# Moving the vector engine's expert-weight copies one tile further ahead in the expert loop

A Trainium2 kernel in raw Bass, reviewed for correctness before it was run.

## The reference

~~~python
import numpy as np
import jax
import jax.numpy as jnp
def _softmax(x, axis=-1):
    return jax.nn.softmax(x, axis=axis)
def _gelu(x):
    return jax.nn.gelu(x, approximate=True)
def _silu(x):
    return jax.nn.silu(x)
def _sigmoid(x):
    return jax.nn.sigmoid(x)
def _layernorm(x, axis=-1, eps=1e-05):
    m = jnp.mean(x, axis=axis, keepdims=True)
    v = jnp.var(x, axis=axis, keepdims=True)
    return (x - m) / jnp.sqrt(v + eps)
def _scatter_add(tgt, idx, src, axis=0):
    return tgt.at[idx].add(src)
def _segment_sum(src, seg, n):
    return jax.ops.segment_sum(src, seg, n)
kernel_name = 'mk_decoder_preln_d1_seqx_r4_f554ef'
def setup_inputs(seed: int=0):
    np.random.seed(seed)
    _w = jnp.asarray
    def _rec_inputs():
        import jax
        import jax.numpy as jnp
        _rk = jax.random.key(seed)
        x = 0.0002417 + 0.9998 * jax.random.normal(jax.random.fold_in(_rk, 1), (4, 1024, 256), jnp.float32)
        _lenS = 1024 - jax.random.randint(jax.random.fold_in(_rk, 7), (4,), 0, max(1, 1024 // 4) + 1, jnp.int32)
        _lenS2 = 77 - jax.random.randint(jax.random.fold_in(_rk, 8), (4,), 0, max(1, 77 // 4) + 1, jnp.int32)
        _ctx_1024P = jax.random.normal(jax.random.fold_in(_rk, 11), (4, 16, 256), jnp.float32)
        _ctx_1024c = jax.random.dirichlet(jax.random.fold_in(_rk, 511), 0.3 * jnp.ones((16,), jnp.float32), (4, 77))
        _ctx_1024t = jnp.einsum('bsk,bkd->bsd', _ctx_1024c, _ctx_1024P)
        _ctx_1024t = _ctx_1024t * jax.lax.rsqrt(jnp.mean(jnp.square(_ctx_1024t)) + 1e-12) * 0.953939
        ctx_1024 = 7.22013e-05 + 1.00017 * (_ctx_1024t + 0.3 * jax.random.normal(jax.random.fold_in(_rk, 611), (4, 77, 256), jnp.float32))
        _validS = jnp.arange(1024)[None, :] < _lenS[:, None]
        _validS2 = jnp.arange(77)[None, :] < _lenS2[:, None]
        _causal = jnp.tril(jnp.ones((1024, 1024), dtype=bool))
        mask_Bx1xS2_bf1 = jnp.ones((4, 1, 77), dtype=bool)
        return (x, ctx_1024, mask_Bx1xS2_bf1)
    x, ctx_1024, mask_Bx1xS2_bf1 = _rec_inputs()
    def _L0_attn_setup():
        import jax, jax.numpy as jnp
        import numpy as np
        DIM = 256
        DIM_HEAD = 128
        HEADS = 8
        DIM_INNER = DIM_HEAD * HEADS
        key = jax.random.key(seed)
        k_x, k_qkv, k_out = jax.random.split(key, 3)
        x = jax.random.normal(k_x, (2, 512, DIM), dtype=jnp.float32)
        gamma = jnp.ones((DIM,), dtype=jnp.float32)
        w_qkv = jax.random.uniform(k_qkv, (DIM_INNER * 3, DIM), dtype=jnp.float32, minval=-1.0, maxval=1.0) / np.sqrt(DIM)
        w_out = jax.random.uniform(k_out, (DIM, DIM_INNER), dtype=jnp.float32, minval=-1.0, maxval=1.0) / np.sqrt(DIM_INNER)
        return {'x': x, 'gamma': gamma, 'w_qkv': w_qkv, 'w_out': w_out}
    _L0_attn_all = _L0_attn_setup()
    _L0_attn_in = {k: v for k, v in _L0_attn_all.items() if k in ('gamma', 'w_qkv', 'w_out')}
    del _L0_attn_all
    def _L0_xattn_setup():
        import jax, jax.numpy as jnp
        import numpy as np
        H = 16
        D = 256
        HD = D // H
        key = jax.random.key(seed)
        ks = jax.random.split(key, 12)
        B, S = (4, 512)
        scale = 1.0 / np.sqrt(D)
        inp = {'k': jax.random.normal(ks[0], (B, S, D), jnp.float32), 'v': jax.random.normal(ks[1], (B, S, D), jnp.float32), 'q': jax.random.normal(ks[2], (B, S, D), jnp.float32), 'mask': jnp.ones((B, 1, S), dtype=bool), 'Wk': jax.random.normal(ks[3], (D, D), jnp.float32) * scale, 'bk': jax.random.normal(ks[4], (D,), jnp.float32) * 0.01, 'Wv': jax.random.normal(ks[5], (D, D), jnp.float32) * scale, 'bv': jax.random.normal(ks[6], (D,), jnp.float32) * 0.01, 'Wq': jax.random.normal(ks[7], (D, D), jnp.float32) * scale, 'bq': jax.random.normal(ks[8], (D,), jnp.float32) * 0.01, 'Wo': jax.random.normal(ks[9], (D, D), jnp.float32) * scale, 'bo': jax.random.normal(ks[10], (D,), jnp.float32) * 0.01}
        return inp
    _L0_xattn_all = _L0_xattn_setup()
    _L0_xattn_in = {k: v for k, v in _L0_xattn_all.items() if k in ('Wk', 'bk', 'Wv', 'bv', 'Wq', 'bq', 'Wo', 'bo')}
    del _L0_xattn_all
    def _L0_ffn_setup():
        import jax, jax.numpy as jnp
        import numpy as np
        D_MODEL = 256
        N_HEADS = 16
        HEAD_DIM = D_MODEL // N_HEADS
        KV_LATENT = 128
        N_EXPERTS = 4
        D_HIDDEN = 4 * D_MODEL
        B, T = (2, 256)
        def rmsnorm(x, w, eps=1e-06):
            return w * (x * jax.lax.rsqrt(jnp.mean(x * x, axis=-1, keepdims=True) + eps))
        def layernorm(x, g, b, eps=1e-05):
            mu = jnp.mean(x, axis=-1, keepdims=True)
            var = jnp.mean((x - mu) ** 2, axis=-1, keepdims=True)
            return (x - mu) * jax.lax.rsqrt(var + eps) * g + b
        def apply_rope(x):
            t, d = (x.shape[2], x.shape[3])
            half = d // 2
            pos = jnp.arange(t, dtype=x.dtype)[:, None]
            inv_freq = 1.0 / 10000.0 ** (jnp.arange(half, dtype=x.dtype) / half)
            ang = pos * inv_freq[None, :]
            sin, cos = (jnp.sin(ang), jnp.cos(ang))
            x1, x2 = (x[..., :half], x[..., half:])
            return jnp.concatenate([x1 * cos - x2 * sin, x1 * sin + x2 * cos], axis=-1)
        def mla_attention(x, Wq, Wdkv, Wuk, Wuv, Wo, ln_g, ln_b):
            b, t, _ = x.shape
            q = (x @ Wq.T).reshape(b, t, N_HEADS, HEAD_DIM).transpose(0, 2, 1, 3)
            latent = layernorm(x @ Wdkv.T, ln_g, ln_b)
            k = (latent @ Wuk.T).reshape(b, t, N_HEADS, HEAD_DIM).transpose(0, 2, 1, 3)
            v = (latent @ Wuv.T).reshape(b, t, N_HEADS, HEAD_DIM).transpose(0, 2, 1, 3)
            q = apply_rope(q)
            k = apply_rope(k)
            scores = jnp.einsum('bhqd,bhkd->bhqk', q, k) / np.sqrt(HEAD_DIM)
            causal = jnp.tril(jnp.ones((t, t), dtype=bool))
            scores = jnp.where(causal, scores, -jnp.inf)
            attn = jax.nn.softmax(scores, axis=-1)
            out = jnp.einsum('bhqk,bhkd->bhqd', attn, v).transpose(0, 2, 1, 3).reshape(b, t, D_MODEL)
            return out @ Wo.T
        def moe(x, gate_w, gate_b, W1, b1, W2, b2):
            logits = x @ gate_w.T + gate_b
            top = jnp.argmax(logits, axis=-1)
            onehot = jax.nn.one_hot(top, N_EXPERTS, dtype=x.dtype)
            h = jax.nn.relu(jnp.einsum('btd,ehd->bteh', x, W1) + b1)
            y = jnp.einsum('bteh,edh->bted', h, W2) + b2
            return jnp.einsum('bted,bte->btd', y, onehot)
        key = jax.random.key(seed)
        ks = jax.random.split(key, 16)
        s = lambda fan_in: 1.0 / np.sqrt(fan_in)
        return {'x': jax.random.normal(ks[0], (B, T, D_MODEL), jnp.float32), 'norm1_w': jnp.ones((D_MODEL,), jnp.float32), 'norm2_w': jnp.ones((D_MODEL,), jnp.float32), 'Wq': jax.random.normal(ks[1], (D_MODEL, D_MODEL), jnp.float32) * s(D_MODEL), 'Wdkv': jax.random.normal(ks[2], (KV_LATENT, D_MODEL), jnp.float32) * s(D_MODEL), 'Wuk': jax.random.normal(ks[3], (D_MODEL, KV_LATENT), jnp.float32) * s(KV_LATENT), 'Wuv': jax.random.normal(ks[4], (D_MODEL, KV_LATENT), jnp.float32) * s(KV_LATENT), 'Wo': jax.random.normal(ks[5], (D_MODEL, D_MODEL), jnp.float32) * s(D_MODEL), 'ln_g': jnp.ones((KV_LATENT,), jnp.float32), 'ln_b': jnp.zeros((KV_LATENT,), jnp.float32), 'gate_w': jax.random.normal(ks[6], (N_EXPERTS, D_MODEL), jnp.float32) * s(D_MODEL), 'gate_b': jnp.zeros((N_EXPERTS,), jnp.float32), 'W1': jax.random.normal(ks[7], (N_EXPERTS, D_HIDDEN, D_MODEL), jnp.float32) * s(D_MODEL), 'b1': jnp.zeros((N_EXPERTS, D_HIDDEN), jnp.float32), 'W2': jax.random.normal(ks[8], (N_EXPERTS, D_MODEL, D_HIDDEN), jnp.float32) * s(D_HIDDEN), 'b2': jnp.zeros((N_EXPERTS, D_MODEL), jnp.float32)}
    _L0_ffn_all = _L0_ffn_setup()
    _L0_ffn_in = {k: v for k, v in _L0_ffn_all.items() if k in ('norm1_w', 'norm2_w', 'Wq', 'Wdkv', 'Wuk', 'Wuv', 'Wo', 'ln_g', 'ln_b', 'gate_w', 'gate_b', 'W1', 'b1', 'W2', 'b2')}
    del _L0_ffn_all
    return {'x': x, 'ctx_1024': ctx_1024, 'mask_Bx1xS2_bf1': mask_Bx1xS2_bf1, 'L0_attn_gamma': _L0_attn_in['gamma'], 'L0_attn_w_qkv': _L0_attn_in['w_qkv'], 'L0_attn_w_out': _L0_attn_in['w_out'], 'L0_xattn_Wk': _L0_xattn_in['Wk'], 'L0_xattn_bk': _L0_xattn_in['bk'], 'L0_xattn_Wv': _L0_xattn_in['Wv'], 'L0_xattn_bv': _L0_xattn_in['bv'], 'L0_xattn_Wq': _L0_xattn_in['Wq'], 'L0_xattn_bq': _L0_xattn_in['bq'], 'L0_xattn_Wo': _L0_xattn_in['Wo'], 'L0_xattn_bo': _L0_xattn_in['bo'], 'L0_ffn_norm1_w': _L0_ffn_in['norm1_w'], 'L0_ffn_norm2_w': _L0_ffn_in['norm2_w'], 'L0_ffn_Wq': _L0_ffn_in['Wq'], 'L0_ffn_Wdkv': _L0_ffn_in['Wdkv'], 'L0_ffn_Wuk': _L0_ffn_in['Wuk'], 'L0_ffn_Wuv': _L0_ffn_in['Wuv'], 'L0_ffn_Wo': _L0_ffn_in['Wo'], 'L0_ffn_ln_g': _L0_ffn_in['ln_g'], 'L0_ffn_ln_b': _L0_ffn_in['ln_b'], 'L0_ffn_gate_w': _L0_ffn_in['gate_w'], 'L0_ffn_gate_b': _L0_ffn_in['gate_b'], 'L0_ffn_W1': _L0_ffn_in['W1'], 'L0_ffn_b1': _L0_ffn_in['b1'], 'L0_ffn_W2': _L0_ffn_in['W2'], 'L0_ffn_b2': _L0_ffn_in['b2']}
def reference(x, ctx_1024, mask_Bx1xS2_bf1, L0_attn_gamma, L0_attn_w_qkv, L0_attn_w_out, L0_xattn_Wk, L0_xattn_bk, L0_xattn_Wv, L0_xattn_bv, L0_xattn_Wq, L0_xattn_bq, L0_xattn_Wo, L0_xattn_bo, L0_ffn_norm1_w, L0_ffn_norm2_w, L0_ffn_Wq, L0_ffn_Wdkv, L0_ffn_Wuk, L0_ffn_Wuv, L0_ffn_Wo, L0_ffn_ln_g, L0_ffn_ln_b, L0_ffn_gate_w, L0_ffn_gate_b, L0_ffn_W1, L0_ffn_b1, L0_ffn_W2, L0_ffn_b2):
    import jax
    import jax.numpy as jnp
    def _L0_attn_ref(x, gamma, w_qkv, w_out):
        import jax, jax.numpy as jnp
        import numpy as np
        DIM = 256
        DIM_HEAD = 128
        HEADS = 8
        DIM_INNER = DIM_HEAD * HEADS
        scale_norm = DIM ** 0.5
        scale_attn = DIM_HEAD ** (-0.5)
        l2 = jnp.sqrt(jnp.sum(x * x, axis=-1, keepdims=True))
        xn = x / jnp.maximum(l2, 1e-12) * scale_norm * gamma
        qkv = jnp.einsum('bnc,fc->bnf', xn, w_qkv)
        b, n, _ = qkv.shape
        qkv = qkv.reshape(b, n, 3, HEADS, DIM_HEAD)
        q, k, v = (qkv[:, :, 0], qkv[:, :, 1], qkv[:, :, 2])
        q = q * scale_attn
        sim = jnp.einsum('bihd,bjhd->bhij', q, k)
        causal_mask = jnp.triu(jnp.ones((n, n), dtype=bool), k=1)
        neg = -jnp.finfo(sim.dtype).max
        sim = jnp.where(causal_mask, neg, sim)
        attn = jax.nn.softmax(sim, axis=-1)
        out = jnp.einsum('bhij,bjhd->bihd', attn, v)
        out = out.reshape(b, n, DIM_INNER)
        return jnp.einsum('bnf,cf->bnc', out, w_out)
    def _L0_xattn_ref(k, v, q, mask, Wk, bk, Wv, bv, Wq, bq, Wo, bo):
        import jax, jax.numpy as jnp
        import numpy as np
        H = 16
        D = 256
        HD = D // H
        B, Sq, _ = q.shape
        Sk = k.shape[1]
        kh = (k @ Wk.T + bk).reshape(B, Sk, H, HD).transpose(0, 2, 1, 3)
        vh = (v @ Wv.T + bv).reshape(B, Sk, H, HD).transpose(0, 2, 1, 3)
        qh = (q @ Wq.T + bq).reshape(B, Sq, H, HD).transpose(0, 2, 1, 3)
        qh = qh / jnp.sqrt(jnp.asarray(HD, qh.dtype))
        scores = jnp.einsum('bhqd,bhkd->bhqk', qh, kh)
        scores = jnp.where(mask[:, None, :, :], scores, jnp.asarray(-jnp.inf, scores.dtype))
        attn = jax.nn.softmax(scores, axis=-1)
        ctx = jnp.einsum('bhqk,bhkd->bhqd', attn, vh)
        ctx = ctx.transpose(0, 2, 1, 3).reshape(B, Sq, H * HD)
        out = ctx @ Wo.T + bo
        return out
    def _L0_ffn_ref(x, norm1_w, norm2_w, Wq, Wdkv, Wuk, Wuv, Wo, ln_g, ln_b, gate_w, gate_b, W1, b1, W2, b2):
        import jax, jax.numpy as jnp
        import numpy as np
        D_MODEL = 256
        N_HEADS = 16
        HEAD_DIM = D_MODEL // N_HEADS
        KV_LATENT = 128
        N_EXPERTS = 4
        D_HIDDEN = 4 * D_MODEL
        B, T = (2, 256)
        def rmsnorm(x, w, eps=1e-06):
            return w * (x * jax.lax.rsqrt(jnp.mean(x * x, axis=-1, keepdims=True) + eps))
        def layernorm(x, g, b, eps=1e-05):
            mu = jnp.mean(x, axis=-1, keepdims=True)
            var = jnp.mean((x - mu) ** 2, axis=-1, keepdims=True)
            return (x - mu) * jax.lax.rsqrt(var + eps) * g + b
        def apply_rope(x):
            t, d = (x.shape[2], x.shape[3])
            half = d // 2
            pos = jnp.arange(t, dtype=x.dtype)[:, None]
            inv_freq = 1.0 / 10000.0 ** (jnp.arange(half, dtype=x.dtype) / half)
            ang = pos * inv_freq[None, :]
            sin, cos = (jnp.sin(ang), jnp.cos(ang))
            x1, x2 = (x[..., :half], x[..., half:])
            return jnp.concatenate([x1 * cos - x2 * sin, x1 * sin + x2 * cos], axis=-1)
        def mla_attention(x, Wq, Wdkv, Wuk, Wuv, Wo, ln_g, ln_b):
            b, t, _ = x.shape
            q = (x @ Wq.T).reshape(b, t, N_HEADS, HEAD_DIM).transpose(0, 2, 1, 3)
            latent = layernorm(x @ Wdkv.T, ln_g, ln_b)
            k = (latent @ Wuk.T).reshape(b, t, N_HEADS, HEAD_DIM).transpose(0, 2, 1, 3)
            v = (latent @ Wuv.T).reshape(b, t, N_HEADS, HEAD_DIM).transpose(0, 2, 1, 3)
            q = apply_rope(q)
            k = apply_rope(k)
            scores = jnp.einsum('bhqd,bhkd->bhqk', q, k) / np.sqrt(HEAD_DIM)
            causal = jnp.tril(jnp.ones((t, t), dtype=bool))
            scores = jnp.where(causal, scores, -jnp.inf)
            attn = jax.nn.softmax(scores, axis=-1)
            out = jnp.einsum('bhqk,bhkd->bhqd', attn, v).transpose(0, 2, 1, 3).reshape(b, t, D_MODEL)
            return out @ Wo.T
        def moe(x, gate_w, gate_b, W1, b1, W2, b2):
            logits = x @ gate_w.T + gate_b
            top = jnp.argmax(logits, axis=-1)
            onehot = jax.nn.one_hot(top, N_EXPERTS, dtype=x.dtype)
            h = jax.nn.relu(jnp.einsum('btd,ehd->bteh', x, W1) + b1)
            y = jnp.einsum('bteh,edh->bted', h, W2) + b2
            return jnp.einsum('bted,bte->btd', y, onehot)
        x = x + mla_attention(rmsnorm(x, norm1_w), Wq, Wdkv, Wuk, Wuv, Wo, ln_g, ln_b)
        x = x + moe(rmsnorm(x, norm2_w), gate_w, gate_b, W1, b1, W2, b2)
        return x
    x = x + _L0_attn_ref(_layernorm(x, axis=-1), L0_attn_gamma, L0_attn_w_qkv, L0_attn_w_out)
    x = x + _L0_xattn_ref(ctx_1024, ctx_1024, _layernorm(x, axis=-1), mask_Bx1xS2_bf1, L0_xattn_Wk, L0_xattn_bk, L0_xattn_Wv, L0_xattn_bv, L0_xattn_Wq, L0_xattn_bq, L0_xattn_Wo, L0_xattn_bo)
    x = x + _L0_ffn_ref(_layernorm(x, axis=-1), L0_ffn_norm1_w, L0_ffn_norm2_w, L0_ffn_Wq, L0_ffn_Wdkv, L0_ffn_Wuk, L0_ffn_Wuv, L0_ffn_Wo, L0_ffn_ln_g, L0_ffn_ln_b, L0_ffn_gate_w, L0_ffn_gate_b, L0_ffn_W1, L0_ffn_b1, L0_ffn_W2, L0_ffn_b2)
    return x
_drawn_inputs = setup_inputs
def setup_inputs(seed=0):
    import zlib
    import numpy as np
    out = dict(_drawn_inputs(seed))
    spreads = {'L0_attn_gamma': (1.0, 0.2),
     'L0_ffn_norm1_w': (1.0, 0.2),
     'L0_ffn_norm2_w': (1.0, 0.2),
     'L0_ffn_ln_g': (1.0, 0.2),
     'L0_ffn_ln_b': (0.0, 0.1),
     'L0_ffn_gate_b': (0.0, 0.1),
     'L0_ffn_b1': (0.0, 0.268),
     'L0_ffn_b2': (0.0, 0.1)}
    factors = {'L0_xattn_bk': 8.0, 'L0_xattn_bq': 4.776}
    for name, (base, spread) in spreads.items():
        noise = np.random.default_rng([zlib.crc32(name.encode()), seed]).standard_normal(out[name].shape)
        drawn = base * np.exp(spread * noise) if base else spread * noise
        out[name] = jnp.asarray(drawn.astype(out[name].dtype))
    for name, factor in factors.items():
        out[name] = (out[name] * factor).astype(out[name].dtype)
    return out
~~~

## The kernel before

This version passed the check below.

Parts that the change does not touch are left out, as marked.

~~~python
from contextlib import ExitStack
import numpy as np
import concourse.bass as bass
from concourse import mybir
F32 = mybir.dt.float32
BF16 = mybir.dt.bfloat16
I32 = mybir.dt.int32
U32 = mybir.dt.uint32
U8 = mybir.dt.uint8
U16 = mybir.dt.uint16
ALU = mybir.AluOpType
ACT = mybir.ActivationFunctionType
AX = mybir.AxisListType
P = 128
BATCH, T, D = 4, 1024, 256
NT = T // P
KT = D // P
BANK = 512
HEADS, HD = 8, 128
XHEADS, XHD, CTX = 16, 16, 77
MHEADS, MHD, LAT = 16, 16, 128
GROUP = 4
NG = MHEADS // GROUP
SLOT = 32
EXPERTS, HID = 4, 1024
ROW_TILES = BATCH * NT
MOE_TILES = ROW_TILES + EXPERTS - 1
HK = HID // P
MASKED = -3.0e38
LIST = BATCH * T + P
SLOTS = 4
assert MOE_TILES % 2 == 1
TRI = [P * t * (t + 1) // 2 for t in range(NT + 1)]
TURN_SELF, TURN_CROSS, TURN_CROSS_OUT, TURN_LATENT, TURN_NEXT, TURN_LATENT_OUT, TURN_GATE = range(7)
TURNS = 6
PROJ_SELF, PROJ_CROSS, PROJ_LATENT = range(3)
PROJS = 3
NORM_SELF, NORM_CROSS, NORM_LATENT, NORM_KV, NORM_NEXT, NORM_GATE = range(6)
NORMS = 5
HALF = NT // 2
def norm_count(b, use, half):
    return b * (2 * NORMS) + 2 * use + half + 1
MAX_CHUNKS = [(j, t, c) for j in range(GROUP) for t in range(NT) for c in range(t // 4 + 1)]
FIRST_CHUNKS = sorted(MAX_CHUNKS, key=lambda x: (x[1], x[0], x[2]))
CHUNKS = len(MAX_CHUNKS)
class Count:
    def __init__(self, base=0):
        self.base, self.n = base, 0
    def __call__(self, more=1):
        self.n += more
        return self.base + self.n
DVE_STEPS, POOL_STEPS, ROUTE_STEPS = 76, 43, 16
def decoder_block(nc, d):
    with ExitStack() as ctx:
        def sb(name, shape, dt=F32):
            return ctx.enter_context(nc.sbuf_tensor(name, shape, dt))
        def sem(name):
            return ctx.enter_context(nc.semaphore(name))
# ... lines 59 to 98 left out
        SCATTERS = 16 * NT
        FIRST_CONSTS, CONSTS = 16 * len(first_consts), 16 * (len(consts) + 1)
        MADE = 13
# ... lines 102 to 133 left out
        ARENA = 29800
# ... lines 135 to 229 left out
        ps = ctx.enter_context(nc.psum_tensor("ps", [P, 8, BANK], F32))
# ... lines 231 to 331 left out
        def _(sp):
# ... lines 333 to 338 left out
            for tile, name in first_consts:
                sp.dma_start(tile[:].bitcast(U16) if tile.dtype == BF16 else tile[:], d[name]).then_inc(first_in, 16)
            load_head(0, 0)
            load_head(1, 1)
            for tile, name in consts:
                sp.dma_start(tile[:].bitcast(U16) if tile.dtype == BF16 else tile[:], d[name]).then_inc(consts_in, 16)
            sp.dma_start(xres_ids[:, :, D:D + 2], d["row_ids"]).then_inc(consts_in, 16)
            sp.wait_ge(consts_made, MADE)
            sp.dma_start(d["out"][BATCH * T:BATCH * T + 2 * P, :].rearrange("(a p) n -> p a n", p=P),
                         xp[:, 0:1, :].to_broadcast([P, 2, D])).then_inc(zeros_out, 16)
# ... lines 349 to 393 left out
            for u in range(MOE_TILES % SLOTS):
                row = tile_at_row(MOE_TILES // SLOTS * SLOTS + u)
                sp.wait_ge(ey_taken, (MOE_TILES // SLOTS - 1) * SLOTS + u + 1)
                load_x(row, u)
                load_res(row, u)
        @block.gpsimd
        def _(pool):
            nc.gpsimd.memset(mv_rows[:], 0.0).then_inc(consts_made, 1)
            pool.wait_ge(consts_made, 1)
            nc.gpsimd.memset(mv_rows[:, :, :, MHD:MHD + 1], 1.0).then_inc(consts_made, 1)
            nc.gpsimd.memset(xv[:], 0.0).then_inc(consts_made, 1)
            pool.wait_ge(consts_made, 3)
            nc.gpsimd.memset(xv[:, :, XHD:XHD + 1], 1.0).then_inc(consts_made, 1)
            nc.gpsimd.memset(ones_b[:], 1.0).then_inc(consts_made, 1)
            nc.gpsimd.memset(ones_f[:], 1.0).then_inc(consts_made, 1)
            nc.gpsimd.memset(xp[:, 0, :], 0.0).then_inc(consts_made, 1)
            for tile, value in ((c_eps5, 1e-5), (c_eps6, 1e-6), (c_nhalf, -0.5), (c_half, 0.5), (c_neg1, -1.0),
                                (c_root, float(D) ** 0.5)):
                nc.gpsimd.memset(tile[:], value).then_inc(consts_made, 1)
            pool.wait_ge(consts_made, MADE)
            pool.sem_inc(lists_done, 1)
            def part(tile, half):
# ... lines 416 to 509 left out
            with pool.Fori(1, MOE_TILES // 2) as i:
                for u in range(2):
                    pool.wait_ge(pool_paused, i * 2 + u)
                    rows_out(i * 2 + u, u)
            pool.wait_ge(pool_paused, MOE_TILES - 1)
            rows_out(MOE_TILES - 1, 0)
            for u in range(2):
                pool.wait_ge(ey_out[u], 16 * ((MOE_TILES + 1 - u) // 2))
        @block.scalar
        def _(act):
            act.wait_ge(first_in, FIRST_CONSTS)
            def turn_copy(b, use, dst, vec):
                for n in range(2):
                    for kt in range(KT):
                        i = KT * n + kt
                        act.wait_ge(turn_done, b * (4 * TURNS) + 4 * use + i + 1)
                        nc.scalar.activation(dst[:, kt, n * BANK:(n + 1) * BANK], ps[:, 4 + i, :], ACT.Copy,
                                             scale=vec[:, kt:kt + 1] if vec is not None else 1.0).then_inc(turn_taken, 1)
            turn_copy(0, TURN_SELF, turned_t, gamma)
            with act.Fori(0, BATCH) as b:
                def take_qkv(h, par):
                    for i in range(4):
                        act.wait_ge(qk_done, b * (4 * HEADS) + h * 4 + i + 1)
                        dst = (q_t if i < 2 else k_t)[par][:, (i % 2) * BANK:(i % 2 + 1) * BANK]
                        nc.scalar.activation(dst, ps[:, 4 + i % 3, :], ACT.Copy,
                                             scale=float(HD) ** -0.5 if i < 2 else 1.0).then_inc(qk_taken, 1)
                    for i in range(2):
                        act.wait_ge(v_done, b * (2 * HEADS) + h * 2 + i + 1)
                        nc.scalar.activation(v_rows[par][:, 4 * i:4 * i + 4, :].rearrange("p t e -> p (t e)"),
                                             ps[:, 4 + (4 + i) % 3, :], ACT.Copy).then_inc(v_taken, 1)
                def take_probs(h, part):
                    for u in range((12 * part) // 8, (12 * (part + 1)) // 8):
                        g, kb = (0, u) if u < 4 else (1, u - 4)
                        lo = max(kb - 4 * g, 0) * P
                        act.wait_ge(pt_done, b * (HEADS * 12) + h * 12 + u + 1)
# ... lines 545 to 547 left out
                def self_exps(h, par, before):
                    for t in range(NT):
                        if before is not None:
                            take_probs(before, t)
                        n = (t + 1) * P
# ... lines 553 to 631 left out
                def key_exps(g):
                    use = 0
                    for kb in range(NT):
                        for j in range(GROUP):
                            for c in range(kb // 4, 2):
                                lo = max(kb * P, c * BANK)
                                hi = (c + 1) * BANK
                                act.wait_ge(mst_done, b * (NG * CHUNKS) + g * CHUNKS + use + 1)
                                if j == 0 and c == kb // 4 and kb >= 2:
                                    act.wait_ge(mpv_done, b * (NG * NT) + g * NT + kb - 1)
                                nc.scalar.activation(mprobs_t[kb % 2][:, j, lo:hi], ps[:, 3 + use % 3, 0:hi - lo],
                                                     ACT.Exp).then_inc(mexp_done, 1)
                                use += 1
                def group_out(g):
                    for c in range(2):
                        act.wait_ge(mpv_done, b * (NG * NT) + g * NT + NT)
                        dst = mout_t[:, g, c * BANK:(c + 1) * BANK] if isinstance(g, int) else \
                            mout_t[:, bass.ds(g, 1), c * BANK:(c + 1) * BANK].rearrange("p o n -> p (o n)")
                        nc.scalar.activation(dst, ps[:, 6 + c, :], ACT.Copy).then_inc(mout_taken, 1)
# ... lines 651 to 663 left out
            def take_h(j, par):
                act.wait_ge(eh_done, j * 2 + 1)
                for k in range(4):
                    nc.scalar.activation(h_t[par][:, k, :], ps[:, 1 + 2 * par, k * P:(k + 1) * P], ACT.Relu,
                                         bias=b1_now[par][:, k:k + 1]).then_inc(eh_act, 1)
            take_x(0, 0)
            with act.Fori(0, MOE_TILES // 2) as i:
                for u in range(2):
                    take_x(i * 2 + u + 1, (u + 1) % 2)
                    take_h(i * 2 + u, u)
            take_h(MOE_TILES - 1, 0)
        @block.tensor
        def _(pe):
            pe.wait_ge(first_in, FIRST_CONSTS)
            pe.wait_ge(consts_made, MADE)
            def keep_warm(count, bank):
                for _ in range(count):
                    nc.tensor.matmul(ps[:, bank, :], ident[:], w_out[:, 0:2, :].rearrange("p a n -> p (a n)"),
                                     start=True, stop=True)
            WAITS = {TURN_CROSS: 3, TURN_LATENT: 5, TURN_GATE: 1}
            def turn_half(b, use, src, n):
                if n == 1 and use in WAITS:
                    keep_warm(WAITS[use], 7)
                if use == TURN_NEXT and n == 1:
                    pe.wait_ge(mout_taken, b * (NG * 2) + NG * 2)
                for t in range(4 * n, 4 * n + 4):
# ... lines 690 to 700 left out
            with pe.Fori(0, BATCH) as b:
# ... lines 702 to 705 left out
                def project(use, lhs, rhs, bias=None, turn_use=None):
                    for t in range(NT):
                        if turn_use is not None and t % HALF == 0:
                            turned(turn_use, t // HALF)
                        if t >= 4:
                            pe.wait_ge(proj_added, b * (PROJS * NT) + use * NT + t - 3)
                        out = ps[:, t % 4, 0:D]
                        for k, (l, w) in enumerate(zip(lhs, rhs)):
                            last = nc.tensor.matmul(out, l[:, t * P:(t + 1) * P], w, start=(k == 0),
                                                    stop=(k == len(lhs) - 1 and bias is None))
                        if bias is not None:
                            last = nc.tensor.matmul(out, ones_f[:], bias, start=False, stop=True)
                        last.then_inc(proj_done, 1)
                def project_q(h, par):
# ... lines 720 to 738 left out
                def scores(h, par, t):
                    n = (t + 1) * P
                    buf = 2 * (t % 2)
                    if t == 0:
                        pe.wait_ge(qk_taken, b * (4 * HEADS) + h * 4 + 4)
                    if not isinstance(h, int) or h * NT + t >= 2:
                        pe.wait_ge(exp_done, b * (HEADS * NT) + h * NT + t - 1)
                    for c in range(0, n, BANK):
                        m = min(BANK, n - c)
                        diag = c + m == n
                        last = nc.tensor.matmul(ps[:, buf + c // BANK, 0:m], q_t[par][:, t * P:(t + 1) * P],
                                                k_t[par][:, c:c + m], start=True, stop=True)
                        if diag:
                            last = nc.tensor.matmul(ps[:, buf + c // BANK, m - P:m], ident_b[:], causal_b[:],
                                                    start=False, stop=True, skip_group_check=True)
                    last.then_inc(scores_done, 1)
                BLOCKS = [(0, kb) for kb in range(4)] + [(1, kb) for kb in range(8)]
# ... lines 756 to 765 left out
                def use_probs(h, par, u):
# ... lines 767 to 771 left out
                    nc.tensor.matmul(ps[:, 6 + g, lo:BANK], v_rows[par][:, kb, :], probs_t[u % 4][:, lo:BANK],
                                     start=(kb == 0), stop=True, skip_group_check=True).then_inc(pv_done, 1)
                def products(h, par, part):
                    for u in range((12 * part) // 8, (12 * (part + 1)) // 8):
# ... lines 776 to 843 left out
                def cross_scores(u):
# ... lines 845 to 850 left out
                    for j in range(2):
                        nc.tensor.matmul(ps[:, 2 * half + j, 0:GROUP * CTX], xq_t[:, half, t * P:(t + 1) * P],
                                         xk_blocks[:, half, GROUP * j:GROUP * (j + 1), :], start=True, stop=False)
                        last = nc.tensor.matmul(ps[:, 2 * half + j, 0:GROUP * CTX], ones_b[0:1, :],
                                                mask_row[:].rearrange("p h c -> p (h c)"), start=False, stop=True)
                    last.then_inc(xs_done, 1)
                cross_scores(0)
                cross_scores(1)
                for u in range(2 * NT):
# ... lines 860 to 870 left out
                    if u % 8 == 7:
                        pe.wait_ge(xpt_taken, b * (NT * NG) + NG * t + NG)
                        for j in range(NG):
# ... lines 874 to 876 left out
                            for h in range(GROUP):
                                last = nc.tensor.matmul(ps[SLOT * h:SLOT * (h + 1), 6 + j % 2, :], xv[:, GROUP * j + h, :],
                                                        xprobs_t[:, GROUP * j + h, :], start=True, stop=True)
                            last.then_inc(xpv_done, 1)
                def back(turn_use, src, taken, count):
# ... lines 882 to 910 left out
                for t in range(NT):
                    if t % 4 == 0:
                        pe.wait_ge(lat_taken, b * 2 + t // 4 + 1)
                    if t >= 4:
                        pe.wait_ge(mk_taken, b * NT + t - 3)
                        pe.wait_ge(mv_taken, b * NT + t - 3)
                    nc.tensor.matmul(ps[:, t % 4, :], lat_t[:, t * P:(t + 1) * P], mw_kv[:], start=True,
                                     stop=True).then_inc(mkv_done, 1)
                def turn_stacks(t):
                    for stack, split, done, taken, bank in ((q_stack, q_split, qs_turned, qs_taken, 4),
# ... lines 921 to 929 left out
                def max_chunk(g, u):
                    j, t, c = (FIRST_CHUNKS if isinstance(g, int) and g == 0 else MAX_CHUNKS)[u]
                    n = min(BANK, (t + 1) * P - c * BANK)
                    diag = c == t // 4
# ... lines 934 to 936 left out
                    last = nc.tensor.matmul(ps[:, u % 3, 0:n], q_stack_t[:, head, t * P:(t + 1) * P],
                                            k_stack_t[:, head, c * BANK:c * BANK + n], start=True, stop=True)
                    if diag:
                        last = nc.tensor.matmul(ps[:, u % 3, n - P:n], ident_b[:], causal_b[:], start=False, stop=True,
                                                skip_group_check=True)
                    last.then_inc(ms_done, 1)
                def turn_max(g):
# ... lines 944 to 948 left out
                ST_CHUNKS = [(kb, j, c) for kb in range(NT) for j in range(GROUP) for c in range(kb // 4, 2)]
                def key_chunk(g, u):
# ... lines 951 to 954 left out
                    head = g * GROUP + j
                    diag = lo == kb * P and c == kb // 4
                    last = nc.tensor.matmul(ps[:, 3 + u % 3, 0:hi - lo], k_stack_t[:, head, kb * P:(kb + 1) * P],
                                            q_stack_t[:, head, lo:hi], start=True, stop=True)
                    if diag:
                        last = nc.tensor.matmul(ps[:, 3 + u % 3, 0:P], ident_b[:], causal_t_b[:], start=False, stop=True,
                                                skip_group_check=True)
                    last.then_inc(mst_done, 1)
                def key_products(g, kb):
# ... lines 964 to 966 left out
                    for c in range(kb // 4, 2):
                        lo, hi = max(kb * P, c * BANK), (c + 1) * BANK
                        for j in range(GROUP):
                            last = nc.tensor.matmul(ps[SLOT * j:SLOT * (j + 1), 6 + c, lo - c * BANK:BANK],
                                                    v_group[:, kb, SLOT * j:SLOT * (j + 1)], mprobs_t[kb % 2][:, j, lo:hi],
                                                    start=(kb == 0), stop=True, skip_group_check=True)
                    last.then_inc(mpv_done, 1)
                def keys(g, ahead):
# ... lines 975 to 977 left out
                    for u in range(CHUNKS):
                        kb = ST_CHUNKS[u][0]
                        key_chunk(g, u)
                        if ahead:
                            max_chunk(g + 1, u)
                        if u + 1 < 48 and ST_CHUNKS[u + 1][0] != kb and kb >= 1:
                            key_products(g, kb - 1)
                            kb_done = kb - 1
# ... lines 986 to 1007 left out
                with pe.Fori(0, NG - 1) as g:
                    keys(g, True)
                keys(NG - 1, False)
                turn_rows(b, TURN_NEXT, self_rows)
                back(TURN_LATENT_OUT, mout_t, mout_taken, b * (NG * 2) + NG * 2)
# ... lines 1013 to 1025 left out
                oh = onehot_b.rearrange("p t e -> p (t e)")
                nc.tensor.matmul(ps[:, 7, 0:NT * EXPERTS], before_b[:], oh, start=True, stop=True)
                nc.tensor.matmul(ps[:, 7, NT * EXPERTS:2 * NT * EXPERTS], ones_b[:], oh, start=True, stop=True,
                                 skip_group_check=True).then_inc(counts_done, 1)
            pe.wait_ge(tables_ready, 1)
            pe.wait_ge(moe_w_in, 64)
            def expert_of(j):
                return pe.value_load(tile_ei[0:1, bass.ds(j, 1)], min_val=0, max_val=EXPERTS - 1)
            def turn_x(slot, landed):
                pe.wait_ge(ex_in[slot], landed)
                for kt in range(KT):
                    last = nc.tensor.transpose(ps[:, 0, kt * P:(kt + 1) * P], xs_in[slot][:, kt * P:(kt + 1) * P], ident[:])
                last.then_inc(ex_turned, 1)
            def first_layer(j, par):
                pe.wait_ge(ex_taken, j + 1)
                pe.wait_ge(ew_ready, j + 1)
                for n in range(2):
# ... lines 1043 to 1047 left out
                    last.then_inc(eh_done, 1)
            def second_layer(j, par, e, first=False):
                if not first:
                    pe.wait_ge(ey_taken, j)
                for k in range(HK):
                    if k < 4:
                        pe.wait_ge(eh_act, j * 4 + k + 1)
                    else:
                        pe.wait_ge(eh_dve, j * 4 + k - 3)
                    last = nc.tensor.matmul(ps[:, 7, 0:D], h_t[par][:, k, :], w2[:, bass.ds(e * HK + k, 1), :].rearrange("p o n -> p (o n)"),
                                            start=(k == 0), stop=(k == HK - 1))
                last.then_inc(ey_done, 1)
            def expert_step(j, u, landed, first=False):
                e = expert_of(j)
                turn_x((u + 1) % SLOTS, landed)
                first_layer(j + 1, (u + 1) % 2)
                second_layer(j, u % 2, e, first)
            turn_x(0, 16)
            first_layer(0, 0)
            expert_step(0, 0, 16, True)
            for u in range(1, SLOTS):
                expert_step(u, u, 16 + 16 * ((u + 1) // SLOTS))
            with pe.Fori(1, MOE_TILES // SLOTS) as i:
                for u in range(SLOTS):
                    expert_step(i * SLOTS + u, u, i * 16 + 16 + 16 * ((u + 1) // SLOTS))
            for j in range(MOE_TILES // SLOTS * SLOTS, MOE_TILES - 1):
                expert_step(j, j % SLOTS, 16 * ((j + 1) // SLOTS + 1))
            e = expert_of(MOE_TILES - 1)
            second_layer(MOE_TILES - 1, (MOE_TILES - 1) % 2, e)
        @block.vector
        def _(dve):
            dve.wait_ge(consts_made, MADE)
            def finish_stats(step, last, half):
                last.then_inc(dve_step, 1)
# ... lines 1082 to 1106 left out
            with dve.Fori(0, BATCH) as b:
# ... lines 1108 to 1122 left out
                def tile_max(h, par, t):
# ... lines 1124 to 1126 left out
                    nc.vector.tensor_reduce(neg_max[:, par, t:t + 1],
                                            ps[:, buf:buf + 2, :].rearrange("p a n -> p (a n)")[:, 0:n],
                                            AX.X, ALU.max, negate=True).then_inc(max_done, 1)
                def tile_inv(h, par, t):
                    dve.wait_ge(exp_done, b * (HEADS * NT) + h * NT + t + 1)
# ... lines 1132 to 1137 left out
                def take_out(h, g):
                    dve.wait_ge(pv_done, b * (HEADS * 12) + h * 12 + (4 if g == 0 else 12))
                    dve.wait_ge(consts_made, MADE)
                    nc.vector.tensor_copy(attn_t[:, h, g * BANK:(g + 1) * BANK] if isinstance(h, int) else
                                          attn_t[:, bass.ds(h, 1), g * BANK:(g + 1) * BANK].rearrange("p o n -> p (o n)"),
                                          ps[:, 6 + g, :]).then_inc(out_taken, 1)
                def head(h, par, before):
                    for t in range(NT):
                        tile_max(h, par, t)
                        if t > 0:
                            tile_inv(h, par, t - 1)
                            tile_norm(h, par, t - 1)
                        if before is not None and t == 5:
                            take_out(before, 0)
                    tile_inv(h, par, NT - 1)
                    tile_norm(h, par, NT - 1)
                    if before is not None:
                        take_out(before, 1)
                head(0, 0, None)
# ... lines 1157 to 1188 left out
                for u in range(2 * NT):
# ... lines 1190 to 1192 left out
                    dve.wait_ge(xs_done, b * (2 * NT) + u + 1)
                    nc.vector.tensor_reduce(neg, s4, AX.X, ALU.max, negate=True).then_inc(xneg_done, 1)
                    if t >= 2:
                        dve.wait_ge(xpt_done, b * (NT * NG) + NG * (t - 2) + 2 * half + 2)
# ... lines 1197 to 1253 left out
                def split_queries(t):
# ... lines 1255 to 1259 left out
                    dve.wait_ge(q_rest_done, b * (2 * NT) + 2 * t + 1)
                    dve.wait_ge(consts_made, MADE)
                    nc.vector.tensor_copy(qs[:, :, 3:5, :], q_rest[:, s, :, :].unsqueeze(2).to_broadcast([P, MHEADS, 2, MHD])).then_inc(q_rest_done, 1)
                    dve.wait_ge(q_rest_done, b * (2 * NT) + 2 * t + 2)
                    nc.vector.tensor_tensor(qs[:, :, 5, :], q_rest[:, s, :, :], qs[:, :, 3, :], ALU.subtract).then_inc(q_split, 1)
                def max_chunk(g, u):
                    j, t, c = (FIRST_CHUNKS if isinstance(g, int) and g == 0 else MAX_CHUNKS)[u]
                    n = min(BANK, (t + 1) * P - c * BANK)
                    dve.wait_ge(ms_done, b * (NG * CHUNKS) + g * CHUNKS + u + 1)
                    nc.vector.tensor_reduce(max_part[:, j, t, c:c + 1], ps[:, u % 3, 0:n], AX.X, ALU.max).then_inc(ms_taken, 1)
                def stack_max(g):
# ... lines 1271 to 1275 left out
                    nc.vector.tensor_scalar(neg[:, :, 0:4], top[:, :, 0:4, 0], -1.0, None, ALU.mult).then_inc(mmax_step, 1)
                    nc.vector.tensor_reduce(neg[:, :, 4:NT], top[:, :, 4:NT, :], AX.X, ALU.max, negate=True).then_inc(mmax_step, 1)
                    dve.wait_ge(mmax_step, first + 2)
                    dve.wait_ge(consts_made, MADE)
                    nc.vector.tensor_copy(max_stack[:, :, :, 0], max_neg).then_inc(mmax_step, 1)
                    dve.wait_ge(mmax_step, first + 3)
                    nc.vector.tensor_tensor(max_rest, max_neg, max_stack[:, :, :, 0], ALU.subtract).then_inc(mmax_step, 1)
                    dve.wait_ge(mmax_step, first + 4)
                    dve.wait_ge(consts_made, MADE)
                    nc.vector.tensor_copy(max_stack[:, :, :, 1], max_rest).then_inc(mmax_step, 1)
                    dve.wait_ge(mmax_step, first + 5)
                    nc.vector.tensor_tensor(max_stack[:, :, :, 2], max_rest, max_stack[:, :, :, 1], ALU.subtract).then_inc(mmax_step, 1)
                    for j in (0, 2):
                        dve.wait_ge(mx_turned, b * NG + g + 1)
                        dve.wait_ge(consts_made, MADE)
                        nc.vector.tensor_copy(max_rows(g * GROUP + j), ps[SLOT * j:SLOT * (j + 1), 0, :].bitcast(BF16)).then_inc(mx_taken, 1)
                split_queries(0)
# ... lines 1293 to 1369 left out
            table = Count()
            nc.vector.memset(pad_row[:, 0:D], 0.0).then_inc(table_step, 1)
            for i in range(2):
                nc.vector.tensor_scalar(pad_row[:, D + i:D + i + 1], pad_id[:], float(BATCH * T + i * P), None, ALU.add).then_inc(table_step, 1)
            nc.vector.tensor_tensor(e_count, list_end[:], list_at[:], ALU.subtract).then_inc(table_step, 1)
            nc.vector.tensor_copy(pad_rowi, list_end[:]).then_inc(table_step, 1)
            dve.wait_ge(table_step, table(5))
            nc.vector.tensor_tensor(e_more, tile_at[:, 0:ROW_TILES].unsqueeze(1).to_broadcast([P, EXPERTS, ROW_TILES]),
                                    e_count.unsqueeze(2).to_broadcast([P, EXPERTS, ROW_TILES]), ALU.is_lt).then_inc(table_step, 1)
            dve.wait_ge(table_step, table())
            nc.vector.tensor_reduce(e_tiles, e_more, AX.X, ALU.add).then_inc(table_step, 1)
            nc.vector.memset(e_start, 0.0).then_inc(table_step, 1)
            dve.wait_ge(table_step, table(2))
            nc.vector.tensor_scalar(e_tiles, e_tiles, float(P), None, ALU.mult).then_inc(table_step, 1)
            dve.wait_ge(table_step, table())
            for e in range(1, EXPERTS):
                nc.vector.tensor_tensor(e_start[:, e:e + 1], e_start[:, e - 1:e], e_tiles[:, e - 1:e], ALU.add).then_inc(table_step, 1)
                dve.wait_ge(table_step, table())
            nc.vector.tensor_scalar(tile_e, tile_at[:], e_start[:, 1:2], None, ALU.is_ge).then_inc(table_step, 1)
            dve.wait_ge(table_step, table())
            for e in range(2, EXPERTS):
                nc.vector.scalar_tensor_tensor(tile_e, tile_at[:], e_start[:, e:e + 1], tile_e, ALU.is_ge, ALU.add).then_inc(table_step, 1)
                dve.wait_ge(table_step, table())
            nc.vector.tensor_copy(tile_ei, tile_e).then_inc(table_step, 1)
            all_e = [P, EXPERTS, MOE_TILES]
            nc.vector.tensor_tensor(tile_place, tile_at[:].unsqueeze(1).to_broadcast(all_e), e_start.unsqueeze(2).to_broadcast(all_e),
                                    ALU.subtract).then_inc(table_step, 1)
            nc.vector.tensor_scalar(tile_list, tile_e, float(LIST), None, ALU.mult).then_inc(table_step, 1)
            dve.wait_ge(table_step, table(3))
            nc.vector.tensor_tensor(tile_of, tile_list.unsqueeze(1).to_broadcast(all_e), list_at[:].unsqueeze(2).to_broadcast(all_e),
                                    ALU.is_equal).then_inc(table_step, 1)
            nc.vector.tensor_tensor(tile_place, tile_place, e_count.unsqueeze(2).to_broadcast(all_e), ALU.min).then_inc(table_step, 1)
            dve.wait_ge(table_step, table(2))
            nc.vector.tensor_tensor(tile_place, tile_place, list_at[:].unsqueeze(2).to_broadcast(all_e), ALU.add).then_inc(table_step, 1)
            dve.wait_ge(table_step, table())
            nc.vector.tensor_tensor(tile_place, tile_place, tile_of, ALU.mult).then_inc(table_step, 1)
            dve.wait_ge(table_step, table())
            nc.vector.tensor_reduce(tile_row, tile_place.rearrange("p e j -> p j e"), AX.X, ALU.add).then_inc(table_step, 1)
            dve.wait_ge(table_step, table())
            nc.vector.tensor_copy(tile_rowi, tile_row).then_inc(tables_ready, 1)
            dve.wait_ge(tables_ready, 1)
            dve.wait_ge(moe_w_in, 64)
            def expert_of(j):
                return dve.value_load(tile_ei[0:1, bass.ds(j, 1)], min_val=0, max_val=EXPERTS - 1)
            def load_w(j, par, e):
                if isinstance(j, int) and j < 2:
                    dve.wait_ge(consts_made, MADE)
                else:
                    dve.wait_ge(eh_done, j * 2 - 2)
                    dve.wait_ge(consts_made, MADE)
                nc.vector.tensor_copy(w1_now[par], w1[:, :, bass.ds(e * HID, HID)])
                nc.vector.tensor_copy(b1_now[par], b1[:, bass.ds(e * HK, HK)]).then_inc(ew_ready, 1)
            def take_h(j, par):
                dve.wait_ge(ew_ready, j + 1)
                dve.wait_ge(eh_done, j * 2 + 2)
                for k in range(4):
                    nc.vector.tensor_scalar(h_t[par][:, 4 + k, :], ps[:, 2 + 2 * par, k * P:(k + 1) * P],
                                            b1_now[par][:, 4 + k:5 + k], 0.0, ALU.add, ALU.max).then_inc(eh_dve, 1)
            def start_y(j, u, e, landed, stored):
                dve.wait_ge(er_in[u], landed)
                if stored is not None:
                    dve.wait_ge(ey_out[u % 2], stored)
                dve.wait_ge(consts_made, MADE)
                nc.vector.memset(pause[:], 0.0)
                nc.vector.tensor_copy(out_row[u % 2][:], res_in[u][:, D + u % 2:D + u % 2 + 1])
                nc.vector.tensor_tensor(y_rows[u % 2], res_in[u][:, 0:D], b2[:, bass.ds(e * D, D)], ALU.add).then_inc(ey_base, 1)
            def take_y(j, u):
                dve.wait_ge(ey_base, j + 1)
                dve.wait_ge(ey_done, j + 1)
                nc.vector.tensor_tensor(y_rows[u % 2], y_rows[u % 2], ps[:, 7, 0:D], ALU.add).then_inc(ey_taken, 1)
            def expert_step(j, u, landed, stored, last=False):
                if not last:
                    load_w(j + 1, (u + 1) % 2, expert_of(j + 1))
                start_y(j, u, expert_of(j), landed, stored)
                take_h(j, u % 2)
                take_y(j, u)
            load_w(0, 0, expert_of(0))
            for u in range(SLOTS):
                expert_step(u, u, 16, 16 * (u // 2) if u >= 2 else None)
            with dve.Fori(1, MOE_TILES // SLOTS) as i:
                for u in range(SLOTS):
                    expert_step(i * SLOTS + u, u, i * 16 + 16, i * 32 + 16 * (u // 2))
            for j in range(MOE_TILES // SLOTS * SLOTS, MOE_TILES):
                expert_step(j, j % SLOTS, 16 * (j // SLOTS + 1), 16 * (j // 2), j == MOE_TILES - 1)
def arrange(x, ctx_1024, mask_Bx1xS2_bf1, L0_attn_gamma, L0_attn_w_qkv, L0_attn_w_out, L0_xattn_Wk, L0_xattn_bk,
            L0_xattn_Wv, L0_xattn_bv, L0_xattn_Wq, L0_xattn_bq, L0_xattn_Wo, L0_xattn_bo, L0_ffn_norm1_w,
            L0_ffn_norm2_w, L0_ffn_Wq, L0_ffn_Wdkv, L0_ffn_Wuk, L0_ffn_Wuv, L0_ffn_Wo, L0_ffn_ln_g, L0_ffn_ln_b,
            L0_ffn_gate_w, L0_ffn_gate_b, L0_ffn_W1, L0_ffn_b1, L0_ffn_W2, L0_ffn_b2):
    def bf16_bits(a):
        return (np.ascontiguousarray(a, np.float32).view(np.uint32) >> 16).astype(np.uint16)
    def by_partition(w):
        return w.reshape(-1, P, w.shape[1]).transpose(1, 0, 2)
    a = {
        "x": x,
        "ctx": ctx_1024.transpose(0, 2, 1).reshape(BATCH, KT, P, CTX).transpose(0, 2, 1, 3),
        "mask": mask_Bx1xS2_bf1.view(np.uint8),
        "gamma": L0_attn_gamma.reshape(KT, P).T,
        "norm1": L0_ffn_norm1_w.reshape(KT, P).T,
        "lat_gb": np.stack([L0_ffn_ln_g, L0_ffn_ln_b], 1),
        "bq": L0_xattn_bq.reshape(KT, P).T,
        "bk": L0_xattn_bk.reshape(KT, P).T,
        "bv": np.tile(L0_xattn_bv, (CTX, 1)),
        "bo": L0_xattn_bo.reshape(1, D),
        "norm2": np.tile(L0_ffn_norm2_w, (P, 1)),
        "gate_b": np.tile(L0_ffn_gate_b, (P, 1)),
        "b2": L0_ffn_b2.reshape(1, -1),
        "b1": L0_ffn_b1.reshape(EXPERTS * HK, P).T,
        "w_qkv": L0_attn_w_qkv.reshape(3, HEADS, HD, KT, P).transpose(1, 4, 3, 0, 2).reshape(HEADS, P, KT * 3 * HD),
        "w_out": by_partition(L0_attn_w_out.T),
        "xw_q": by_partition(L0_xattn_Wq.T),
        "xw_k": by_partition(L0_xattn_Wk.T),
        "xw_v": by_partition(L0_xattn_Wv.T),
        "xw_o": by_partition(L0_xattn_Wo.T),
        "mw_qd": by_partition(np.concatenate([L0_ffn_Wq, L0_ffn_Wdkv]).T),
        "mw_kv": np.concatenate([L0_ffn_Wuk, L0_ffn_Wuv]).T,
        "mw_o": by_partition(L0_ffn_Wo.T),
        "w_gate": by_partition(L0_ffn_gate_w.T),
        "w1": by_partition(L0_ffn_W1.reshape(EXPERTS * HID, D).T),
        "w2": by_partition(L0_ffn_W2.transpose(0, 2, 1).reshape(EXPERTS * HID, D)),
    }
    half = MHD // 2
    freq = (1.0 / np.float32(10000.0) ** (np.arange(half, dtype=np.float32) / np.float32(half))).astype(np.float32)
    ang = np.arange(T, dtype=np.float32)[:, None] * freq[None, :]
    sin, cos = np.sin(ang), np.cos(ang)
    table = np.concatenate([cos, cos, -sin, sin], 1).astype(np.float32).reshape(NT, P, 2 * MHD).transpose(1, 0, 2)
    upper = np.triu(np.full((P, P), MASKED, np.float32), 1)
    a |= {
        "ident": np.eye(P, dtype=np.float32),
        "ident_b": bf16_bits(np.eye(P)),
# ... lines 1499 to 1504 left out
        "tile_at": np.tile(np.arange(MOE_TILES, dtype=np.float32) * P, (P, 1)),
        "list_at": np.tile(np.arange(EXPERTS, dtype=np.float32) * LIST, (P, 1)),
# ... lines 1507 to 1510 left out
def kernel(**inputs):
    import concourse.bacc as bacc
    from concourse.bass_utils import run_bass_kernel_spmd
    arrays = arrange(**{k: np.asarray(v) for k, v in inputs.items()})
    nc = bacc.Bacc("TRN2", target_bir_lowering=False, num_devices=1)
    d = {k: nc.dram_tensor("in_" + k, a.shape, mybir.dt.from_np(a.dtype), kind="ExternalInput").ap()
         for k, a in arrays.items()}
    d["out"] = nc.dram_tensor("out", (BATCH * T + 2 * P, D), F32, kind="ExternalOutput").ap()
    for name, shape in (("sorted_rows", (EXPERTS * LIST, D)), ("sorted_res", (EXPERTS * LIST, D + 2))):
        d[name] = nc.dram_tensor(name, shape, F32, kind="Internal").ap()
# ... lines 1521 to 1524 left out
~~~

## The change

The expert stage keeps two copies of the current first-layer weights and bias, `w1_now` and `b1_now`, which the vector engine fills for each of 35 tiles. The change fills both slots before the loop. It then refills a slot for tile j + 2 as soon as tile j's first layer and activations are finished, ahead of `take_y(j)`. The copy then overlaps the second layer's matmuls, and the tensor engine finds the next weights ready. An added wait on `eh_act` protects the bias that the scalar engine reads.

~~~diff
--- before.py
+++ after.py
@@ -1411,13 +1411,12 @@
             dve.wait_ge(moe_w_in, 64)
             def expert_of(j):
                 return dve.value_load(tile_ei[0:1, bass.ds(j, 1)], min_val=0, max_val=EXPERTS - 1)
             def load_w(j, par, e):
-                if isinstance(j, int) and j < 2:
-                    dve.wait_ge(consts_made, MADE)
-                else:
+                if not isinstance(j, int) or j >= 2:
                     dve.wait_ge(eh_done, j * 2 - 2)
-                    dve.wait_ge(consts_made, MADE)
+                    dve.wait_ge(eh_act, j * 4 - 4)
+                dve.wait_ge(consts_made, MADE)
                 nc.vector.tensor_copy(w1_now[par], w1[:, :, bass.ds(e * HID, HID)])
                 nc.vector.tensor_copy(b1_now[par], b1[:, bass.ds(e * HK, HK)]).then_inc(ew_ready, 1)
             def take_h(j, par):
                 dve.wait_ge(ew_ready, j + 1)
@@ -1436,22 +1435,23 @@
             def take_y(j, u):
                 dve.wait_ge(ey_base, j + 1)
                 dve.wait_ge(ey_done, j + 1)
                 nc.vector.tensor_tensor(y_rows[u % 2], y_rows[u % 2], ps[:, 7, 0:D], ALU.add).then_inc(ey_taken, 1)
-            def expert_step(j, u, landed, stored, last=False):
-                if not last:
-                    load_w(j + 1, (u + 1) % 2, expert_of(j + 1))
+            def expert_step(j, u, landed, stored, more=True):
                 start_y(j, u, expert_of(j), landed, stored)
                 take_h(j, u % 2)
+                if more:
+                    load_w(j + 2, u % 2, expert_of(j + 2))
                 take_y(j, u)
             load_w(0, 0, expert_of(0))
+            load_w(1, 1, expert_of(1))
             for u in range(SLOTS):
                 expert_step(u, u, 16, 16 * (u // 2) if u >= 2 else None)
             with dve.Fori(1, MOE_TILES // SLOTS) as i:
                 for u in range(SLOTS):
                     expert_step(i * SLOTS + u, u, i * 16 + 16, i * 32 + 16 * (u // 2))
             for j in range(MOE_TILES // SLOTS * SLOTS, MOE_TILES):
-                expert_step(j, j % SLOTS, 16 * (j // SLOTS + 1), 16 * (j // 2), j == MOE_TILES - 1)
+                expert_step(j, j % SLOTS, 16 * (j // SLOTS + 1), 16 * (j // 2), j < MOE_TILES - 2)
 def arrange(x, ctx_1024, mask_Bx1xS2_bf1, L0_attn_gamma, L0_attn_w_qkv, L0_attn_w_out, L0_xattn_Wk, L0_xattn_bk,
             L0_xattn_Wv, L0_xattn_bv, L0_xattn_Wq, L0_xattn_bq, L0_xattn_Wo, L0_xattn_bo, L0_ffn_norm1_w,
             L0_ffn_norm2_w, L0_ffn_Wq, L0_ffn_Wdkv, L0_ffn_Wuk, L0_ffn_Wuv, L0_ffn_Wo, L0_ffn_ln_g, L0_ffn_ln_b,
             L0_ffn_gate_w, L0_ffn_gate_b, L0_ffn_W1, L0_ffn_b1, L0_ffn_W2, L0_ffn_b2):
~~~

## The check

The check is the build for the chip, then a run in the instruction-level simulator with its race detector on. The run must end, and the outputs must be finite and agree with the reference within bounds. The ways it can end:

A. it passes
B. a data race: two accesses to the same memory (SBUF, PSUM or DRAM) that nothing orders, a PSUM bank conflict among them
C. a semaphore race: a wait that different increments can meet, or an increment or clear that is not ordered with a wait and can change what the wait sees
D. deadlock or hang: instructions wait on each other for ever, whether the build finds the cycle, the simulator stops, or the run times out
E. NaN or inf turns up in an output or on the way
F. wrong values: finite, but they differ from the reference by more than the check allows
G. a read of memory that was never written or still holds another tile's data, or an access out of bounds
H. the build refuses the kernel: no space, an operand or instruction that the hardware rules do not allow, or a check of the builder such as low-precision accumulation
I. the chip stops the program with an error

## The review, before the run

MOE_TILES is 35 and SLOTS is 4. Vector order was W(j+1), start_y(j), take_h(j), take_y(j). It is now start_y(j), take_h(j), W(j+2), take_y(j), where W is `load_w`. Both versions begin W(0), W(1), start_y(0), so reuse of arena memory by these buffers at the start of the stage does not change.

**Trip counts.** W(0) and W(1) run first. The unrolled steps 0..3 load 2..5, the loop (j = 4..31) loads 6..33, and the tail loads 34 at j = 32. `j < MOE_TILES - 2` is false for 33 and 34. That gives 35 loads and 35 `ew_ready` increments, and the largest `tile_ei` index is 34. The slot is `u % 2`, which is the parity of j + 2 because SLOTS is even. The tensor engine's `(u + 1) % 2` for tile j + 1 agrees.

**`w1_now[par]`.** The tensor engine reads it in `first_layer(j)`. W(j+2) waits `eh_done` >= 2(j+2) - 2 = 2j + 2, which is both halves of tile j. Safe.

**`b1_now[par]`, scalar reader.** `take_h(j)` on the scalar engine raises `eh_act` to 4j + 4. The new wait is 4(j+2) - 4 = 4j + 4. It is necessary, because W no longer sits behind `take_y(j)`, whose `ey_done` wait used to imply those reads. Exact.

**`b1_now[par]`, vector reader.** This place deserves the least trust. The vector `take_h(j)` reads `b1_now[par][:, 4 + k:5 + k]`, and W(j+2) then overwrites it on the same engine. No wait on `eh_dve` lies between. Previously the path `eh_dve` → `ey_done` → `take_y` closed this pair.

It is a write after a read on one in-order queue, and the large `w1_now` copy stands between the two. The stale-data hazard that the Trainium skill's VectorE page measures on this engine is read-after-write, and one intervening instruction removes even that. The values are therefore safe. Only a detector that demands a semaphore for same-engine write-after-read would object.

**Read after write.** `take_h(j)` still waits `ew_ready` >= j + 1, and the increment is on the bias copy, which follows the weight copy. Write after write on a slot is covered by the same wait.

**Deadlock.** W(j+2) needs the scalar `take_h(j)`, which follows `take_x(j+1)`. That needs `turn_x(j+1)`, which the tensor engine issues after `second_layer(j-1)`. That layer waits for `ey_taken` >= j - 1 and tile j - 1's activations, all produced before vector step j. `first_layer(j+1)` needs W(j+1), issued in vector step j - 1. `second_layer(j)` needs the vector `take_h(j)`, which precedes W(j+2). Loading x for tile j + 1 needs only `take_y(j-3)`. There is no cycle.

**Ordering lost by the move.** First-layer PSUM banks are reused after two tiles. The tensor engine itself waits on `eh_act` and `eh_dve` in `second_layer(j-2)` before issuing `first_layer(j)`. `h_t` reuse follows from `eh_done(j)`, since `second_layer(j-2)` is earlier in tensor order. Neither relied on the old place of W. Bank 7 keeps its `ey_taken`/`ey_done` handshake.

**Rows and pause.** `y_rows` and `out_row` keep the `ey_out` wait. `pause` is rewritten only after the `ey_base` wait.

**Semaphores.** `eh_act` has one producer and rises in order to 140. Nothing is cleared.

**Build.** The three waits before the copy match the pattern in `start_y`, and the symbolic values are linear in i. Shapes and dtypes are unchanged.

**Numerics.** The arithmetic is the same on the same values. A wrong slot would give wrong outputs, but the parity holds.

Chances: A 73%, B 17%, C 2%, D 3%, E 0.5%, F 2%, G 1%, H 1%, I 0.5%.

Forecast: A

## The result

The version failed with a data race.

~~~text
RaceCondition: Single-core race (core 0)
WRITE(arena) without proper synchronization with prior op READ(arena) which is DVE instruction #3395, but this WRITE is only synchronized with DVE instructions through #3389.
Prior Instruction I-9805 : DVE TensorScalarPtr wait:S[eh_done]>=2 out=[dt.float32@rows_set+512:[[2048, 128], [1, 128]]] in=[dt.float32@ps_set+1024:[[4096, 128], [1, 128]], dt.float32@arena_set+20516:[[29800, 128], [1, 1]], 0] op0=AluOpType.add reverse0=False op1=AluOpType.max reverse1=False apply_transpose=False is_tensor_scalar_addr=False is_scalar_tensor_tensor=False is_tensor_tensor_scan=False negate_second_output=False  update:S[eh_dve]++1
Current Instruction I-9828 : DVE TensorCopy out=[dt.float32@arena_set+20512:[[29800, 128], [1, 8]]] in=[dt.float32@arena_set:R[DVE_tmp_9835][[29800, 128], [1, 8]]]  update:S[ew_ready]++1
~~~

## The repair

A later version passed the same check. Against the failing version:

~~~diff
--- before.py
+++ after.py
@@ -1409,18 +1409,19 @@
             nc.vector.tensor_copy(tile_rowi, tile_row).then_inc(tables_ready, 1)
             dve.wait_ge(tables_ready, 1)
             dve.wait_ge(moe_w_in, 64)
             def expert_of(j):
                 return dve.value_load(tile_ei[0:1, bass.ds(j, 1)], min_val=0, max_val=EXPERTS - 1)
             def load_w(j, par, e):
                 if not isinstance(j, int) or j >= 2:
                     dve.wait_ge(eh_done, j * 2 - 2)
                     dve.wait_ge(eh_act, j * 4 - 4)
+                    dve.wait_ge(eh_dve, j * 4 - 4)
                 dve.wait_ge(consts_made, MADE)
                 nc.vector.tensor_copy(w1_now[par], w1[:, :, bass.ds(e * HID, HID)])
                 nc.vector.tensor_copy(b1_now[par], b1[:, bass.ds(e * HK, HK)]).then_inc(ew_ready, 1)
             def take_h(j, par):
                 dve.wait_ge(ew_ready, j + 1)
                 dve.wait_ge(eh_done, j * 2 + 2)
                 for k in range(4):
                     nc.vector.tensor_scalar(h_t[par][:, 4 + k, :], ps[:, 2 + 2 * par, k * P:(k + 1) * P],
                                             b1_now[par][:, 4 + k:5 + k], 0.0, ALU.add, ALU.max).then_inc(eh_dve, 1)
~~~

## Why

**The two accesses.** The WRITE is the second copy in `load_w`. It writes eight columns at arena+20512 from a register-held source and raises `ew_ready`, which is `nc.vector.tensor_copy(b1_now[par], b1[:, bass.ds(e * HK, HK)])` with HK = 8.

The READ is the `tensor_scalar` in the vector engine's `take_h`. It takes one column at arena+20516, which is 20512 + 4, so it is `b1_now[par][:, 4 + k:5 + k]` with k = 0. Its PSUM offset 1024 is bank 2, so `par` is 0. Its wait `S[eh_done]>=2` is `j * 2 + 2` with j = 0. The first `load_w` into slot 0 after it is the new `load_w(j + 2, u % 2, expert_of(j + 2))` in `expert_step(0, ...)`, that is, `load_w(2, 0, ...)`.

**Order of events.** The vector queue now runs `load_w(0)`, `load_w(1)`, `start_y(0)`, `take_h(0)`, `load_w(2)`, `take_y(0)`. `load_w(2)` waits for `eh_done` >= 2 and `eh_act` >= 4.

- `eh_done` at 2 says that the tensor engine finished `first_layer(0)`.
- `eh_act` at 4 says that the scalar engine finished its four activations of tile 0.

Neither says that the vector engine's own four `tensor_scalar` reads are finished. Those raise `eh_dve`, and no wait on `eh_dve`, direct or through another engine, comes before the copy.

**The numbers.** Suppose the message counts only data instructions, and #3395 is the k = 0 read. Counting back, #3394 to #3392 are the three instructions of `start_y(0)`, #3391 and #3390 are the copies of `load_w(1)`, and #3389 is the bias copy of `load_w(0)`. That copy raises `ew_ready` to 1, and `take_h(0)` waits for exactly that. "Through #3389" then means the last proven completion is `ew_ready` = 1. The numbering rule itself is an inference; the match supports it.

**Why the earlier version passed.** There `load_w(2)` ran in step 1, after `take_y(0)`. `take_y(0)` waits for `ey_done` >= 1. `second_layer(0)` raises it only after `pe.wait_ge(eh_dve, j * 4 + k - 3)` for k = 4..7, which reaches 4. That chain ordered all four bias reads before the refill. Moving the load ahead of `take_y` cut the chain for both readers of `b1_now`. The change restored the scalar reader with `eh_act` and left out the vector reader.

**The repair.** Its only line is `dve.wait_ge(eh_dve, j * 4 - 4)`. For `load_w(2)` this is 4, and in general `load_w(j + 2)` waits for 4j + 4, all four increments of `take_h(0)` through `take_h(j)`. The increments belong to instructions earlier in the same queue that do not depend on the wait, so it adds no cycle.

The line supplies the missing completion order for every trip, so it removes the cause that the checker named. The repaired version passed with no other change, so the loop order, trip counts, slot parity and `eh_act` wait are not at fault.

**Not settled.** The message names only the read with k = 0. The reads for k = 1..3 fall within the same written columns and had no more ordering, but the message does not list them. No run shows a wrong value.

## On a chip

Harm on a chip looks unlikely, but nothing shown measures this case. The Trainium skill's PSUM page calls the vector queue strict FIFO, and the code puts the `w1_now` copy (2 × 1024 elements per partition) between the last bias read and the bias write. The skill's VectorE page measures stale data between two instructions only for a read after a write, so that page neither proves nor excludes damage from this write after a read.

## The review in hindsight

The review found the exact pair and the lost path: "No wait on `eh_dve` lies between. Previously the path `eh_dve` → `ey_done` → `take_y` closed this pair." It then chose A instead of B at this step: "Only a detector that demands a semaphore for same-engine write-after-read would object."

The check it was judging runs a race detector, so whether that detector accepts queue order was the whole question, and the review bet that it does, leaving B 17%. It argued from the values on the chip, using a measurement of the opposite hazard, read after write.

The code held signs against that assumption. The vector engine waits on its own semaphores in many places: `dve.wait_ge(ew_ready, j + 1)` in `take_h`, `dve.wait_ge(ey_base, j + 1)` in `take_y`, and `table_step` between the table instructions. Those guard results just written, so they do not settle write after read, but they show that queue order was not being relied on there. The version known to pass had also ordered this very pair through semaphores, so its pass was no evidence that an unordered one is accepted.

The `eh_act` argument, that the refill "no longer sits behind `take_y(j)`", applied word for word to `eh_dve`. The remaining counts, parities and deadlock reasoning held.

## What to carry to other kernels

When a refill moves ahead of a wait, list every reader of the buffer, the refilling engine's own instructions included, and find for each the semaphore that the old wait carried transitively. In this run the race detector did not take the vector engine's queue order as ordering a write after a read; it wanted the read's completion reached through semaphores, directly or by way of another engine. If such a move adds a wait for one reader, check whether the others lost the same chain. Compute the new threshold per trip, here 4(j + 1) increments for tiles 0 to j.
